# A change to a kernel

A Trainium2 kernel in raw Bass. Each change is traced through the code before it is run; then its result is given, and at the end why.

## The inputs

From the reference program:

~~~python
kernel_name = 'mk_hybrid_d1_jaxref_r8_65fd55'
~~~

The reference program's inputs, by name, type and shape:

~~~text
L0_attn_a_x: float32 [4, 1024, 128]
L0_attn_a_conv_w: float32 [128, 1, 4]
L0_attn_a_conv_b: float32 [128]
L0_attn_a_qk_w: float32 [256, 128]
L0_attn_a_v_w: float32 [256, 128]
L0_attn_a_g_w: float32 [256, 128]
L0_attn_a_g_b: float32 [256]
L0_attn_a_o_w: float32 [128, 256]
L0_attn_a_ln_g: float32 [128]
L0_attn_a_ln_b: float32 [128]
L0_attn_a_freqs: float32 [16, 16]
L0_attn_a_gamma: float32 [16, 1, 1]
L0_attn_b_Wq: float32 [128, 128]
L0_attn_b_Wk: float32 [128, 128]
L0_attn_b_Wv: float32 [128, 128]
L0_attn_b_Wo: float32 [128, 128]
L0_ffn_wqkv: float32 [2, 128, 1536]
L0_ffn_q_scale: float32 [2, 64]
L0_ffn_k_scale: float32 [2, 64]
L0_ffn_wo: float32 [2, 512, 128]
L0_ffn_ln_g: float32 [2, 128]
L0_ffn_ln_b: float32 [2, 128]
L0_ffn_w1: float32 [2, 128, 682]
L0_ffn_b1: float32 [2, 682]
L0_ffn_w2: float32 [2, 341, 128]
L0_ffn_b2: float32 [2, 128]
~~~

## The kernel

This version passes the check below. Parts that the changes do not touch are left out, as marked.

~~~python
import math
from contextlib import ExitStack
import concourse.bass as bass
from concourse import mybir
P = 128
NB, T = 4, 1024
NT = T // P
PAD = 4
EPS = 1e-5
F32 = mybir.dt.float32
BF16 = mybir.dt.bfloat16
ALU = mybir.AluOpType
ACT = mybir.ActivationFunctionType
AX_X = mybir.AxisListType.X
DEPTH = 2
NH, DH = 8, 64
INNER = NH * DH
NPAIR = NH // 2
WIN = 64
WK = P + WIN
HID_DIM = P * 4 * 2 // 3
NHC = 3
HC = -(-HID_DIM // NHC)
QUAD = 4
NQ = NH // QUAD
NSTEP = NB * NQ
LAG = 3
PR = 4
CT = 2
TABLES = CT + 1 + 10 * CT + 2
BH, BD = 16, 8
BG = 4
NG = NB * BH // BG
PARTS = 3
KS9 = PARTS * PARTS * BD
def hidden(j):
    return min(HC, HID_DIM - j * HC)
class Count:
    def __init__(self, sem, per, credit=0):
        self.sem, self.per, self.credit = sem, per, credit
    def at(self, g, k):
        return g * self.per + (self.credit + k)
def allocators(nc, ctx, prefix):
    def sb(name, shape, dt=F32):
        return ctx.enter_context(nc.sbuf_tensor(prefix + name, shape, dt))
    def ps(name, shape, dt=F32):
        return ctx.enter_context(nc.psum_tensor(prefix + name, shape, dt))
    def sem(name):
        return nc.alloc_semaphore(prefix + name)
    return sb, ps, sem
class Norm:
    N = 512
    def __init__(self, sb, sem, keep, chunks, banks, sq=None):
        self.keep, self.chunks, self.banks = keep, chunks, banks
        self.sq = sb("n_sq", [P, 2, self.N]) if sq is None else sq
        self.hc = sb("n_hc", [P, 2, self.N])
        self.rs = sb("n_rs", [P, 2, self.N])
        self.s_centred = sem("n_centred")
        self.s_squared = sem("n_squared")
        self.s_copied = sem("n_copied")
        self.s_var = sem("n_var")
        self.s_ln = sem("n_ln")
        self.s_rstd = sem("n_rstd")
        self.s_out = sem("n_out")
# ... lines 65 to 111 left out
def ffn_stage(nc, d, keep, stage):
    X, ident = keep["X"], keep["ident"]
    with nc.cleanup_on_exit(), ExitStack() as ctx:
        sb, ps, sem = allocators(nc, ctx, f"ffn{stage}_")
        Y = sb("Y", [P, 2, NB, PAD + T])
        U = sb("U", [P, NB, PAD + T])
        Wqkv = sb("Wqkv", [P, 3, INNER])
        Wo = sb("Wo", [P, NPAIR, P])
        W1 = sb("W1", [P, 2, NHC, HC])
        W2 = sb("W2", [HC, NHC, P])
        B1 = sb("B1", [HC, 2, NHC])
        B2 = sb("B2", [P, 1])
        LG = sb("LG", [P, 1])
        LB = sb("LB", [P, 1])
        QS = sb("QS", [P, 2, DH])
        rope = sb("rope", [P, 2, NT, 2, DH])
        rope0 = sb("rope0", [P, NT, 2, DH])
        masks = sb("masks", [P, NT, P], BF16)
        H1 = sb("H1", [P, NB, P])
        RAW = sb("RAW", [P, 2, 2, NH, DH])
        SQ = sb("SQ", [P, 2, NH, DH])
        SS = sb("SS", [P, 2 * NH])
        SC = sb("SC", [P, 2, 2 * NH])
        RN = sb("RN", [P, 2, 2 * NH])
        mhalf = sb("mhalf", [P, 2 * NH])
        T1 = sb("T1", [P, 2, 2, NH, DH])
        T2 = sb("T2", [P, 2, 2, NH, DH])
        QK = sb("QK", [P, 2, NPAIR, P])
        QT = sb("QT", [P, 2, NPAIR, 2, P])
        KT = sb("KT", [P, NB, NPAIR, WK])
        Vcur = sb("Vcur", [P, NB, INNER])
        Voff = sb("Voff", [P, NB, INNER])
        NM = sb("NM", [P, PR, QUAD])
        DEN = sb("DEN", [P, PR, QUAD])
        RDEN = sb("RDEN", [P, PR, QUAD])
        PB = sb("PB", [P, PR, QUAD, P])
        PT = sb("PT", [P, 2, QUAD, P])
        OT = sb("OT", [P, NPAIR, NB, P])
        H2 = sb("H2", [P, NB, P])
        HN = sb("HN", [P, NB * P])
        AG = sb("AG", [HC, 2, NHC, NB * P])
        proj_ps = [ps(f"proj{i}", [P, 512]) for i in range(2)]
        score_ps = [ps(f"score{i}", [P, 512]) for i in range(2)]
        turn_ps = [ps(f"turn{i}", [P, 512]) for i in range(2)]
        mlp_ps = [ps(f"mlp{i}", [P, 512]) for i in range(2)]
        norm = Norm(sb, sem, keep, NB * T // Norm.N, [proj_ps[0], proj_ps[1], score_ps[0], score_ps[1]],
                    sq=T1[:, 0, :, :, :].rearrange("p c h k -> p c (h k)"))
        SQ2, HC2, RS = norm.rs[:, 1, :], norm.hc[:, 0, :], norm.rs[:, 0, :]
        s_const, s_w, s_zero, s_scaled, s_added = (sem(n) for n in ("const", "w", "zero", "scaled", "added"))
        s_half = sem("half")
        count = lambda name, per, credit=0: Count(sem(name), per, credit)
        h1_low, h1_high = count("h1_low", 1), count("h1_high", 1)
        qk_proj, v_proj = count("qk_proj", 2 * NB), count("v_proj", NB, 1)
        raw = count("raw", 2 * NB)
        sumsq, clamped, rnorm = count("sumsq", NB, 1), count("clamped", NB, 1), count("rnorm", NB, 2)
        roped, rope_sum, qk = count("roped", NB, 2), count("rope_sum", NB), count("qk", NB, 2)
        qk_turned = count("qk_turned", 2 * NB, 1)
        qt, kshift, kt = count("qt", NB, 1), count("kshift", NB), count("kt", NB, NB)
        vshift, v_ready = count("vshift", NB), count("v_ready", NB, NB)
        scores, negmax, probs = count("scores", NSTEP, NSTEP), count("negmax", NSTEP), count("probs", NSTEP, 2)
        rden, normed = count("rden", NSTEP), count("normed", NSTEP)
        p_turned, pt = count("p_turned", NSTEP, PR), count("pt", NSTEP)
        o, ot = count("o", NSTEP, NSTEP), count("ot", NSTEP, 2)
        MLP_MM = 3 + 2 * NHC + 1
        mlp_mm = count("mlp_mm", MLP_MM, MLP_MM)
        u, h2 = count("u", 1), count("h2", 1)
        centred, squared = count("centred", 1), count("squared", 1)
        lnvar, rstd, hn = count("lnvar", 1), count("rstd", 1), count("hn", 2)
        gate, value = count("gate", NHC, 1), count("value", NHC)
        gelu, hid, ynext = count("gelu", 1), count("hid", 1), count("ynext", 1, NT)
        PROJ_USE = [("qt", 1), ("kt", 1), ("q", 2), ("k", 2), ("v", 2)]
        def proj_use(kind, b):
            place = next(i for i, use in enumerate(PROJ_USE) if use[0] == kind)
            return len(PROJ_USE) * (b - PROJ_USE[place][1]) + place
        def proj_bank(kind, b):
            return proj_ps[proj_use(kind, b) % 2]
        def wait_proj_bank(pe, kind, b, g):
            step, place = divmod(proj_use(kind, b) - 2, len(PROJ_USE))
            was, ahead = PROJ_USE[place]
            c = step + ahead
            if was in "qk":
                pe.wait_ge(raw.sem, raw.at(g, 2 * c + 1 + "qk".index(was)))
            elif was == "v":
                pe.wait_ge(v_ready.sem, v_ready.at(g, c + 1))
            elif was == "qt":
                pe.wait_ge(qt.sem, qt.at(g, c + 1))
            else:
                pe.wait_ge(kt.sem, kt.at(g, c + 1))
        MLP_AT = {(1, 0): 0, (1, 1): 1, (2, 0): 2, (2, 1): 3, (3, 0): 4, (3, 1): 5}
        def groups(eng, enter, attention, quad, mlp):
            def run(g, t, l, now, before, ahead):
                for b in range(NB):
                    if b == 2 and ahead:
                        attention("h1", 0, g + 1, t + 1, l)
                    for r in range(NQ):
                        if now or NQ * b + r < LAG:
                            quad(NQ * b + r, g, t, now, before)
                        name, to = (("turn", b + 1), ("proj", b + 2))[r]
                        if to < NB and now:
                            attention(name, to, g, t, l)
                        if to >= NB and ahead:
                            attention(name, to - NB, g + 1, t + 1, l)
                        if before and (b, r) in MLP_AT:
                            mlp(MLP_AT[b, r], g - 1, t - 1, l)
            with eng.Fori(0, DEPTH) as l:
                enter(l)
                g = l * NT
                attention("h1", 0, g, 0, l)
                attention("proj", 0, g, 0, l)
                attention("turn", 0, g, 0, l)
                attention("proj", 1, g, 0, l)
                run(g, 0, l, True, False, True)
                with eng.Fori(1, NT - 1) as t:
                    run(l * NT + t, t, l, True, True, True)
                run(l * NT + NT - 1, NT - 1, l, True, True, False)
                run(l * NT + NT, NT, l, False, True, False)
        def cols(t, late=0):
            return bass.ds(t * P + (PAD - late), P)
        NLOAD = 2 + 5 * NHC + 5 + 2
        block = ctx.enter_context(nc.Block())
        @block.sync
        def _(sp):
            sp.dma_start(masks[:, :, :], d["band"]).then_inc(s_const, 16)
            sp.wait_ge(s_zero, 2)
            with sp.Fori(0, DEPTH) as l:
                sp.wait_ge(ynext.sem, l * NT + NT)
                def load(dst, src):
                    sp.dma_start(dst, src).then_inc(s_w, 16)
                load(Wqkv[:, :, :], d["wqkv"][bass.ds(l, 1), :, :].rearrange("a k (c n) -> k (a c) n", c=3))
                load(Wo[:, :, :], d["wo"][bass.ds(l, 1), :, :].rearrange("a (q k) n -> k (a q) n", k=P))
                for j in range(NHC):
                    n = hidden(j)
                    for h in range(2):
                        at = h * HID_DIM + j * HC
                        load(W1[:, h, j, 0:n], d["w1"][bass.ds(l, 1), :, at:at + n].rearrange("a k n -> k (a n)"))
                        load(B1[0:n, h, j:j + 1], d["b1"][bass.ds(l, 1), at:at + n].rearrange("a n -> n a"))
                    load(W2[0:n, j, :], d["w2"][bass.ds(l, 1), j * HC:j * HC + n, :].rearrange("a k n -> k (a n)"))
                load(B2[:, :], d["b2"][bass.ds(l, 1), :].rearrange("a n -> n a"))
                load(LG[:, :], d["ln_g"][bass.ds(l, 1), :].rearrange("a n -> n a"))
                load(LB[:, :], d["ln_b"][bass.ds(l, 1), :].rearrange("a n -> n a"))
                load(QS[:, 0, :], d["q_scale"][bass.ds(l, 1), :].broadcast_to([P, DH]))
                load(QS[:, 1, :], d["k_scale"][bass.ds(l, 1), :].broadcast_to([P, DH]))
                load(rope0[:, :, :, :], d["rope"][0])
                sp.wait_ge(s_scaled, 3 * l + 1)
                load(rope0[:, :, :, :], d["rope"][1])
        @block.tensor
        def _(pe):
            norm.tensor(pe, lambda c: X[:, c * 512:(c + 1) * 512])
            pe.wait_ge(s_const, 16)
            pe.sem_inc(scores.sem, scores.credit)
            pe.sem_inc(v_proj.sem, v_proj.credit)
            pe.sem_inc(qk_turned.sem, qk_turned.credit)
            pe.sem_inc(p_turned.sem, p_turned.credit)
            pe.sem_inc(o.sem, o.credit)
            pe.sem_inc(mlp_mm.sem, mlp_mm.credit)
            def enter(l):
                pe.wait_ge(s_w, l * (16 * NLOAD) + 16 * NLOAD)
            def attention(name, n, g, t, l):
                if name == "proj":
                    b = n
                    if b == 0:
                        pe.wait_ge(h1_low.sem, h1_low.at(g, 1))
                        pe.wait_ge(h1_high.sem, h1_high.at(g, 1))
                    for c, kind in enumerate("qkv"):
                        wait_proj_bank(pe, kind, b, g)
                        done = v_proj if kind == "v" else qk_proj
                        pe.matmul(proj_bank(kind, b)[:, :], H1[:, b, :], Wqkv[:, c, :], start=True, stop=True)\
                          .then_inc(done.sem, 1)
                if name == "turn":
                    b = n
                    pe.wait_ge(qk.sem, qk.at(g, b + 1))
                    for c, kind in enumerate(("qt", "kt")):
                        wait_proj_bank(pe, kind, b, g)
                        bank = proj_bank(kind, b)
                        for p in range(NPAIR):
                            last = pe.transpose(bank[:, p * P:(p + 1) * P], QK[:, c, p, :], ident[:, :])
                        last.then_inc(qk_turned.sem, 1)
            def quad(n, g, t, now, before):
                if now:
                    s, b, r = n, n // NQ, n % NQ
                    if r == 0:
                        pe.wait_ge(qt.sem, qt.at(g, b + 1))
                        pe.wait_ge(kt.sem, kt.at(g, b + 1))
                    pe.wait_ge(probs.sem, probs.at(g, s - 1))
                    bank = score_ps[s % 2]
                    mask = masks[:, bass.ds(t, 1), :].broadcast_to([P, QUAD, P])
                    pe.matmul(bank[:, :], keep["identb"][:, :], mask, start=True, stop=True)
                    for i in range(QUAD):
                        p, e = (r * QUAD + i) // 2, i % 2
                        for w in range(2):
                            rows = slice(w * WIN, (w + 1) * WIN)
                            last = pe.matmul(bank[rows, i * P:(i + 1) * P], QT[:, b % 2, p, e, rows],
                                             KT[:, b, p, w * WIN:w * WIN + P], start=False,
                                             stop=True, skip_group_check=True)
                    last.then_inc(scores.sem, 1)
                s = n - (LAG - 1)
                if now if s >= 0 else before:
                    pe.wait_ge(normed.sem, normed.at(g, s + 1))
                    pe.wait_ge(ot.sem, ot.at(g, s - 1))
                    for i in range(QUAD):
                        last = pe.transpose(turn_ps[s % 2][:, i * P:(i + 1) * P], PB[:, s % PR, i, :], ident[:, :])
                    last.then_inc(p_turned.sem, 1)
                s = n - LAG
                if now if s >= 0 else before:
                    b, r = s % NSTEP // NQ, s % NQ
                    pe.wait_ge(pt.sem, pt.at(g, s + 1))
                    if r == 0:
                        pe.wait_ge(v_ready.sem, v_ready.at(g, s // NQ + 1))
                    for i in range(QUAD):
                        head, e = r * QUAD + i, i % 2
                        for w, V in enumerate((Voff, Vcur)):
                            at = (i // 2) * P + w * WIN
                            last = pe.matmul(turn_ps[s % 2][e * DH:(e + 1) * DH, at:at + WIN],
                                             V[:, b, head * DH:(head + 1) * DH],
                                             PT[:, s % 2, i, w * WIN:(w + 1) * WIN], start=True, stop=True)
                    last.then_inc(o.sem, 1)
            def mlp(n, g, t, l):
                bank = mlp_ps
                if n == 0:
                    pe.wait_ge(ot.sem, ot.at(g, NSTEP))
                    pe.wait_ge(gate.sem, gate.at(g - 1, NHC))
                    for p in range(NPAIR):
                        last = pe.matmul(bank[0][:, :], Wo[:, p, :], OT[:, p, :, :], start=(p == 0),
                                         stop=(p == NPAIR - 1))
                    last.then_inc(mlp_mm.sem, 1)
                if n == 1:
                    pe.wait_ge(h2.sem, h2.at(g, 1))
                    pe.wait_ge(ynext.sem, ynext.at(g - 1, 1))
                    pe.matmul(bank[1][:, :], keep["centre"][:, :], H2[:, :, :], start=True, stop=True)\
                      .then_inc(mlp_mm.sem, 1)
                if n == 2:
                    pe.wait_ge(squared.sem, squared.at(g, 1))
                    pe.wait_ge(u.sem, u.at(g, 1))
                    pe.matmul(bank[0][:, :], keep["mean"][:, :], SQ2, start=True, stop=True)\
                      .then_inc(mlp_mm.sem, 1)
                if n in (3, 4):
                    for j in ((0,) if n == 3 else range(1, NHC)):
                        if j == 0:
                            pe.wait_ge(hn.sem, hn.at(g, 2))
                            pe.wait_ge(centred.sem, centred.at(g, 1))
                            pe.wait_ge(lnvar.sem, lnvar.at(g, 1))
                        else:
                            pe.wait_ge(value.sem, value.at(g, j))
                        pe.matmul(bank[1][0:HC, :], W1[:, 0, j, :], HN[:, :], start=True, stop=True)\
                          .then_inc(mlp_mm.sem, 1)
                        if j:
                            pe.wait_ge(gate.sem, gate.at(g, j))
                        pe.matmul(bank[0][0:HC, :], W1[:, 1, j, :], HN[:, :], start=True, stop=True)\
                          .then_inc(mlp_mm.sem, 1)
                if n == 5:
                    pe.wait_ge(hid.sem, hid.at(g, 1))
                    pe.wait_ge(value.sem, value.at(g, NHC))
                    for j in range(NHC):
                        last = pe.matmul(bank[1][:, :], W2[:, j, :], AG[:, 0, j, :], start=(j == 0),
                                         stop=(j == NHC - 1))
                    last.then_inc(mlp_mm.sem, 1)
            groups(pe, enter, attention, quad, mlp)
        @block.scalar
        def _(act):
            norm.scalar(act)
            act.sem_inc(qt.sem, qt.credit)
            act.sem_inc(v_ready.sem, v_ready.credit)
            act.sem_inc(probs.sem, probs.credit)
            act.sem_inc(ot.sem, ot.credit)
            act.wait_ge(norm.s_out, norm.chunks)
            act.wait_ge(s_zero, 5)
            def enter(l):
                act.wait_ge(s_w, l * (16 * NLOAD) + 16 * NLOAD)
            def attention(name, n, g, t, l):
                if name == "h1":
                    act.wait_ge(ynext.sem, ynext.at(g - NT, 1))
                    act.wait_ge(v_proj.sem, v_proj.at(g, 0))
                    act.activation(H1[64:P, :, :], Y[64:P, bass.ds(l, 1), :, cols(t, 1)]
                                   .rearrange("p a b c -> p (a b) c"), ACT.Copy).then_inc(h1_high.sem, 1)
                if name == "proj":
                    b = n
                    act.wait_ge(sumsq.sem, sumsq.at(g, b))
                    act.wait_ge(roped.sem, roped.at(g, b - 1))
                    for c in range(2):
                        act.wait_ge(qk_proj.sem, qk_proj.at(g, 2 * b + c + 1))
                        bank = proj_bank("qk"[c], b)[:, :].rearrange("p (h e) -> p h e", e=DH)
                        act.activation(SQ[:, c, :, :], bank, ACT.Square)
                        act.activation(RAW[:, b % 2, c, :, :], bank, ACT.Copy).then_inc(raw.sem, 1)
                    act.wait_ge(v_proj.sem, v_proj.at(g, b + 1))
                    act.wait_ge(vshift.sem, vshift.at(g, b + 1))
                    bank = proj_bank("v", b)
                    act.activation(Vcur[:, b, :], bank[:, :], ACT.Copy)
                    act.activation(Voff[WIN:P, b, :], bank[0:WIN, :], ACT.Copy).then_inc(v_ready.sem, 1)
                if name == "turn":
                    b = n
                    act.wait_ge(qk_turned.sem, qk_turned.at(g, 2 * b + 1))
                    act.wait_ge(scores.sem, scores.at(g, NQ * (b - 1)))
                    bank = proj_bank("qt", b)[:, :].rearrange("p (q c) -> p q c", q=NPAIR)
                    act.activation(QT[0:DH, b % 2, :, 0, :], bank[0:DH], ACT.Copy)
                    act.activation(QT[DH:P, b % 2, :, 1, :], bank[DH:P], ACT.Copy).then_inc(qt.sem, 1)
            def quad(n, g, t, now, before):
                if now:
                    s = n
                    act.wait_ge(negmax.sem, negmax.at(g, s + 1))
                    act.wait_ge(p_turned.sem, p_turned.at(g, s - PR + 1))
                    for i in range(QUAD):
                        last = act.activation(PB[:, s % PR, i, :], score_ps[s % 2][:, i * P:(i + 1) * P],
                                              ACT.Exp, bias=NM[:, s % PR, i:i + 1],
                                              accum_out=DEN[:, s % PR, i:i + 1])
                    last.then_inc(probs.sem, 1)
                s = n - LAG
                if now if s >= 0 else before:
                    act.wait_ge(o.sem, o.at(g, s + 1))
                    if s == 0:
                        act.wait_ge(mlp_mm.sem, mlp_mm.at(g - 1, 1))
                    b, p = s % NSTEP // NQ, (s % NQ) * QUAD // 2
                    act.activation(OT[:, p:p + QUAD // 2, b, :],
                                   turn_ps[s % 2][:, 0:QUAD // 2 * P].rearrange("p (q c) -> p q c", c=P),
                                   ACT.Copy).then_inc(ot.sem, 1)
            def mlp(n, g, t, l):
                if n == 0:
                    act.wait_ge(u.sem, u.at(g, 1))
                    act.activation(H2[0:64, :, :], U[0:64, :, cols(t)], ACT.Copy)
                    act.activation(H2[64:P, :, :], U[64:P, :, cols(t, 1)], ACT.Copy).then_inc(h2.sem, 1)
                if n == 1:
                    act.wait_ge(centred.sem, centred.at(g, 1))
                    act.activation(SQ2, HC2, ACT.Square).then_inc(squared.sem, 1)
                if n == 2:
                    act.wait_ge(mlp_mm.sem, mlp_mm.at(g, 3))
                    act.activation(RS, mlp_ps[0][:, :], ACT.Ln, bias=keep["eps"][:, :]).then_inc(lnvar.sem, 1)
                    act.wait_ge(lnvar.sem, lnvar.at(g, 1))
                    act.activation(RS, RS, ACT.Exp, scale=-0.5).then_inc(rstd.sem, 1)
                if n in (3, 4):
                    for j in ((0,) if n == 3 else range(1, NHC)):
                        act.wait_ge(mlp_mm.sem, mlp_mm.at(g, 4 + 2 * j))
                        act.activation(AG[:, 0, j, :], mlp_ps[1][0:HC, :], ACT.Identity,
                                       bias=B1[:, 0, j:j + 1]).then_inc(value.sem, 1)
                if n == 4:
                    act.wait_ge(gate.sem, gate.at(g, NHC))
                    act.activation(AG[:, 1, :, :], AG[:, 1, :, :], ACT.Gelu).then_inc(gelu.sem, 1)
            groups(act, enter, attention, quad, mlp)
        @block.vector
        def _(dve):
            dve.memset(W1[:, :, :, :], 0.0).then_inc(s_zero, 1)
            dve.memset(W2[:, :, :], 0.0).then_inc(s_zero, 1)
            dve.memset(Y[:, :, :, 0:PAD], 0.0)
            dve.memset(U[:, :, 0:PAD], 0.0).then_inc(s_zero, 1)
            dve.memset(QT[:, :, :, :, :], 0.0)
            dve.memset(KT[:, :, :, :], 0.0).then_inc(s_zero, 1)
            dve.memset(B1[:, :, :], 0.0).then_inc(s_zero, 1)
            dve.memset(Vcur[:, :, :], 0.0)
            dve.memset(Voff[:, :, :], 0.0).then_inc(s_zero, 1)
            def fill(c, hc, rs):
                b, half = c // 2, c % 2
                return dve.tensor_tensor(Y[:, 0, b, PAD + half * 512:PAD + (half + 1) * 512], hc, rs, ALU.mult)
            norm.vector(dve, fill)
            dve.wait_ge(s_zero, 6)
            dve.wait_ge(norm.s_out, norm.chunks)
            for c in (sumsq, clamped, roped, qk, kt, gate, ynext):
                dve.sem_inc(c.sem, c.credit)
            def enter(l):
                dve.wait_ge(s_w, l * (16 * NLOAD) + 16 * (NLOAD - 1))
                spread = lambda a: a.unsqueeze(1).broadcast_to([P, NT] + list(a.shape[1:]))
                dve.tensor_tensor(rope[:, 0, :, :, :], rope0[:, :, :, :], spread(QS[:, :, :]), ALU.mult)\
                   .then_inc(s_scaled, 1)
                dve.wait_ge(s_w, l * (16 * NLOAD) + 16 * NLOAD)
                for h in range(2):
                    a, b = slice(32 * h, 32 * h + 32), slice(32 - 32 * h, 64 - 32 * h)
                    dve.tensor_tensor(rope[:, 1, :, :, a], rope0[:, :, :, a], spread(QS[:, :, b]), ALU.mult)\
                       .then_inc(s_scaled, 1)
                dve.wait_ge(s_scaled, 3 * l + 3)
            def attention(name, n, g, t, l):
                if name == "h1":
                    dve.wait_ge(ynext.sem, ynext.at(g - NT, 1))
                    dve.wait_ge(v_proj.sem, v_proj.at(g, 0))
                    dve.tensor_copy(H1[0:64, :, :], Y[0:64, bass.ds(l, 1), :, cols(t)]
                                    .rearrange("p a b c -> p (a b) c")).then_inc(h1_low.sem, 1)
                if name == "proj":
                    b = n
                    dve.wait_ge(v_ready.sem, v_ready.at(g - 1, b + 1))
                    dve.wait_ge(o.sem, o.at(g - 1, NQ * (b + 1)))
                    dve.tensor_copy(Voff[0:WIN, b, :], Vcur[WIN:P, b, :]).then_inc(vshift.sem, 1)
                    dve.wait_ge(kt.sem, kt.at(g - 1, b + 1))
                    dve.wait_ge(scores.sem, scores.at(g - 1, NQ * (b + 1)))
                    dve.tensor_copy(KT[:, b, :, 0:WIN], KT[:, b, :, P:WK]).then_inc(kshift.sem, 1)
                    dve.wait_ge(raw.sem, raw.at(g, 2 * b + 2))
                    dve.wait_ge(clamped.sem, clamped.at(g, b))
                    dve.reduce_sum(SS[:, :], SQ[:, :, :, :].rearrange("p c h e -> p (c h) e"), AX_X)\
                       .then_inc(sumsq.sem, 1)
                    tab = lambda k: rope[:, k, bass.ds(t, 1), :, :].rearrange("p a c e -> p (a c) e")
                    spread = lambda a: a.unsqueeze(2).broadcast_to([P, 2, NH, a.shape[-1]])
                    dve.wait_ge(qk.sem, qk.at(g, b - 1))
                    dve.tensor_tensor(T1[:, b % 2, :, :, :], RAW[:, b % 2, :, :, :], spread(tab(0)), ALU.mult)
                    dve.wait_ge(sumsq.sem, sumsq.at(g, b + 1))
                    dve.wait_ge(rnorm.sem, rnorm.at(g, b - 1))
                    dve.tensor_scalar(SC[:, b % 2, :], SS[:, :], 1e-24, None, ALU.max).then_inc(clamped.sem, 1)
                    for h in range(2):
                        a, c = slice(32 * h, 32 * h + 32), slice(32 - 32 * h, 64 - 32 * h)
                        last = dve.tensor_tensor(T2[:, b % 2, :, :, a], RAW[:, b % 2, :, :, c],
                                                 spread(tab(1)[:, :, a]), ALU.mult)
                    last.then_inc(roped.sem, 1)
                if name == "turn":
                    b = n
                    dve.wait_ge(rope_sum.sem, rope_sum.at(g, b + 1))
                    dve.wait_ge(rnorm.sem, rnorm.at(g, b + 1))
                    dve.wait_ge(qk_turned.sem, qk_turned.at(g, 2 * b))
                    dve.tensor_tensor(QK[:, :, :, :].rearrange("p c q (e k) -> p (c q e) k", k=DH),
                                      T1[:, b % 2, :, :, :].rearrange("p c h k -> p (c h) k"),
                                      RN[:, b % 2, :].unsqueeze(2).broadcast_to([P, 2 * NH, DH]), ALU.mult)\
                       .then_inc(qk.sem, 1)
                    dve.wait_ge(qk_turned.sem, qk_turned.at(g, 2 * b + 2))
                    dve.wait_ge(kshift.sem, kshift.at(g, b + 1))
                    dve.tensor_copy(KT[:, b, :, WIN:WK], proj_bank("kt", b)[:, :].rearrange("p (q c) -> p q c", q=NPAIR))\
                       .then_inc(kt.sem, 1)
            def quad(n, g, t, now, before):
                if now:
                    s = n
                    dve.wait_ge(scores.sem, scores.at(g, s + 1))
                    dve.tensor_reduce(NM[:, s % PR, :], score_ps[s % 2][:, :].rearrange("p (i k) -> p i k", i=QUAD),
                                      AX_X, ALU.max, negate=True).then_inc(negmax.sem, 1)
                s = n - 1
                if now if s >= 0 else before:
                    dve.wait_ge(probs.sem, probs.at(g, s + 1))
                    dve.reciprocal(RDEN[:, s % PR, :], DEN[:, s % PR, :]).then_inc(rden.sem, 1)
                s = n - (LAG - 1)
                if now if s >= 0 else before:
                    dve.wait_ge(p_turned.sem, p_turned.at(g, s + 1))
                    dve.tensor_copy(PT[:, s % 2, :, :].rearrange("p i k -> p (i k)"), turn_ps[s % 2][:, :])\
                       .then_inc(pt.sem, 1)
            def mlp(n, g, t, l):
                if n == 0:
                    dve.wait_ge(mlp_mm.sem, mlp_mm.at(g, 1))
                    dve.tensor_tensor(U[:, :, cols(t)], mlp_ps[0][:, :].rearrange("p (b c) -> p b c", b=NB),
                                      Y[:, bass.ds(l, 1), :, cols(t)].rearrange("p a b c -> p (a b) c"), ALU.add)\
                       .then_inc(u.sem, 1)
                if n == 1:
                    dve.wait_ge(mlp_mm.sem, mlp_mm.at(g, 2))
                    dve.tensor_copy(HC2, mlp_ps[1][:, :]).then_inc(centred.sem, 1)
                if n == 2:
                    dve.wait_ge(centred.sem, centred.at(g, 1))
                    dve.wait_ge(rstd.sem, rstd.at(g, 1))
                    dve.tensor_tensor(HN[:, :], HC2, RS, ALU.mult).then_inc(hn.sem, 1)
                    dve.wait_ge(hn.sem, hn.at(g, 1))
                    dve.tensor_scalar(HN[:, :], HN[:, :], LG[:, :], LB[:, :], ALU.mult, ALU.add)\
                       .then_inc(hn.sem, 1)
                if n in (3, 4):
                    for j in ((0,) if n == 3 else range(1, NHC)):
                        dve.wait_ge(mlp_mm.sem, mlp_mm.at(g, 5 + 2 * j))
                        dve.tensor_scalar(AG[:, 1, j, :], mlp_ps[0][0:HC, :], B1[:, 1, j:j + 1], None, ALU.add)\
                           .then_inc(gate.sem, 1)
                if n == 4:
                    dve.wait_ge(gelu.sem, gelu.at(g, 1))
                    dve.wait_ge(value.sem, value.at(g, NHC))
                    dve.tensor_tensor(AG[:, 0, :, :], AG[:, 0, :, :], AG[:, 1, :, :], ALU.mult).then_inc(hid.sem, 1)
                if n == 5:
                    other = l * -1 + 1
                    dve.wait_ge(mlp_mm.sem, mlp_mm.at(g, MLP_MM))
                    dve.scalar_tensor_tensor(
                        out=Y[:, bass.ds(other, 1), :, cols(t)].rearrange("p a b c -> p (a b) c"),
                        in0=mlp_ps[1][:, :].rearrange("p (b c) -> p b c", b=NB), scalar=B2[:, 0:1],
                        in1=U[:, :, cols(t)], op0=ALU.add, op1=ALU.add).then_inc(ynext.sem, 1)
            groups(dve, enter, attention, quad, mlp)
            dve.wait_ge(ynext.sem, ynext.at(DEPTH * NT - 1, 1))
            for b in range(NB):
# ... lines 571 to 574 left out
        def _(pool):
            pool.memset(mhalf[:, :], -0.5).then_inc(s_half, 1)
            pool.wait_ge(s_half, 1)
            pool.sem_inc(rnorm.sem, rnorm.credit)
            def attention(name, n, g, t, l):
                if name == "proj":
                    b = n
                    pool.wait_ge(clamped.sem, clamped.at(g, b + 1))
                    pool.tensor_tensor(RN[:, b % 2, :], SC[:, b % 2, :], mhalf[:, :], ALU.pow).then_inc(rnorm.sem, 1)
                    pool.wait_ge(roped.sem, roped.at(g, b + 1))
                    pool.tensor_tensor(T1[:, b % 2, :, :, :], T1[:, b % 2, :, :, :], T2[:, b % 2, :, :, :], ALU.add)\
                        .then_inc(rope_sum.sem, 1)
            def quad(n, g, t, now, before):
                s = n - 1
                if now if s >= 0 else before:
                    pool.wait_ge(rden.sem, rden.at(g, s + 1))
                    pool.tensor_tensor(PB[:, s % PR, :, :], PB[:, s % PR, :, :],
                                       RDEN[:, s % PR, :].unsqueeze(2).broadcast_to([P, QUAD, P]), ALU.mult)\
                        .then_inc(normed.sem, 1)
            groups(pool, lambda l: None, attention, quad, lambda *a: None)
def attn_a_stage(nc, d, keep):
    X, ident = keep["X"], keep["ident"]
    with nc.cleanup_on_exit(), ExitStack() as ctx:
        sb, ps, sem = allocators(nc, ctx, "attn_a_")
        XIN = sb("XIN", [P, NB * NT, P])
        XN = sb("XN", [P, NB, PAD + T])
# ... lines 601 to 615 left out
        XC = sb("XC", [P, T])
        SQ = sb("SQ", [P, T])
        RAW = sb("RAW", [P, T])
        RN = sb("RN", [P, T])
        Q = sb("Q", [P, PAD + T])
        A = sb("A", [P, T])
        G = sb("G", [P, T])
        M = sb("M", [P, T])
        OUT = sb("OUT", [P, CT, T])
        bank = [ps(f"bank{i}", [P, 512]) for i in range(8)]
# ... lines 626 to 629 left out
        count = lambda name, per, credit=0: Count(sem(name), per, credit)
# ... lines 631 to 639 left out
        NWA = 14
        block = ctx.enter_context(nc.Block())
        @block.sync
        def _(sp):
            for b in range(NB):
                sp.dma_start(XIN[:, b * NT:(b + 1) * NT, :], d["x"][b].rearrange("(t p) c -> p t c", p=P)).then_inc(s_x, 16)
            for n in ("ident", "centre", "mean", "eps", "identb"):
                sp.dma_start(keep[n][:, :], d[n]).then_inc(s_x, 16)
# ... lines 648 to 687 left out
            def product(banks, weights, source):
                for h in range(2):
                    last = pe.matmul(banks[h][:, :], weights, source[:, h * 512:(h + 1) * 512], start=True, stop=True)
                return last
# ... lines 692 to 719 left out
        def both(banks):
            return banks
# ... lines 722 to 733 left out
            def halves(dst, banks, func, **more):
                for h in range(2):
                    last = act.activation(dst[:, h * 512:(h + 1) * 512], banks[h][:, :], func, **more)
                return last
# ... lines 738 to 767 left out
        def _(dve):
# ... lines 769 to 771 left out
            def fill(c, hc, rs):
                b, half = c // 2, c % 2
                return dve.tensor_tensor(XN[:, b, PAD + half * 512:PAD + (half + 1) * 512], hc, rs, ALU.mult)
# ... lines 775 to 779 left out
            BIG = 1.5 * 2.0 ** 23
# ... lines 781 to 783 left out
                def done(ins):
                    nonlocal k
                    k += 1
                    ins.then_inc(s_trig, 1)
                    dve.wait_ge(s_trig, k)
# ... lines 789 to 880 left out
def wait(eng, sem, value):
    if not isinstance(value, int) or value > 0:
        eng.wait_ge(sem, value)
def attn_b_stage(nc, d, keep):
    X = keep["X"]
    with nc.cleanup_on_exit(), ExitStack() as ctx:
        sb, ps, sem = allocators(nc, ctx, "attn_b_")
        XN = sb("XN", [P, NB, T])
        XB = sb("XB", [P, T])
        W = sb("W", [P, 4, P])
# ... lines 891 to 894 left out
        R = sb("R", [P, T])
        RP = sb("RP", [P, 2, PARTS, T], BF16)
        VB = sb("VB", [P, NG, NT, BG, BD + 1])
        VQ = sb("VQ", [P, BG, NT, BD + 1])
        QS = sb("QS", [KS9 + PARTS, BG, T], BF16)
        KS = sb("KS", [KS9 + PARTS, BG, T], BF16)
        ones = sb("ones", [PARTS, BG, T], BF16)
        NX = sb("NX", [P, 2, 2, NT])
        NM = sb("NM", [P, 2, NT])
        NP = sb("NP", [P, 2, PARTS, NT], BF16)
        NR = sb("NR", [P, 2, NT])
        zeros = sb("zeros", [P, NT])
        MT = sb("MT", [PARTS * NT, 2, P], BF16)
        PT = sb("PT", [P, 4, T])
        OS = sb("OS", [BD + 1, 2, T])
        OA = sb("OA", [P, 2, T])
        DA = sb("DA", [P, 2, T])
# ... lines 912 to 914 left out
        qk_dram = nc.dram_tensor("attn_b_qk_parts", (2, PARTS, NB * P, T), BF16, kind="Internal").ap()
        o_dram = nc.dram_tensor("attn_b_o", (NB * BH, BD + 1, T), F32, kind="Internal").ap()
        norm = Norm(sb, sem, keep, NB * T // 512, [o_ps[0], o_ps[1], s1_ps[0], s1_ps[1]])
        s_w, s_set, s_zeros = sem("w"), sem("set"), sem("zeros")
        count = lambda name, per: Count(sem(name), per)
# ... lines 920 to 924 left out
        UNITS = 13
        TURN = 3
# ... lines 927 to 936 left out
        CHUNKS = [(i, c) for i in reversed(range(NT)) for c in range(i // 4 + 1)]
        SLOTS = [1, 1, 1, 1, 1, 1, 2, 2, 2, 1]
        assert len(CHUNKS) == UNITS - 1 and sum(SLOTS) == UNITS
        def over_groups(eng, step, last=NG):
            for h in range(BG):
                step(0, h, True, h >= 1, h >= 2)
            with eng.Fori(1, last) as n:
                for h in range(BG):
                    step(n, h, True, True, True)
        def over_sequences(eng, work):
            work(0)
            with eng.Fori(1, NB) as b:
                work(b)
        def chunk_keys(i, c):
            return c * 512, min((c + 1) * 512, (i + 1) * P)
        block = ctx.enter_context(nc.Block())
        @block.sync
        def _(sp):
# ... lines 955 to 962 left out
            def store_parts(b):
                for w in range(2):
                    sp.wait_ge(p3.sem, p3.at(b, w + 1))
                    sp.dma_start(qk_dram[w][:, bass.ds(b * P, P), :].rearrange("a c t -> c a t"), RP[:, w, :, :])\
                      .then_inc(s_parts_out[w], 16)
# ... lines 968 to 970 left out
            def load(n, h):
                rows = bass.ds(n * (BG * BD) + h * BD, BD)
                for a in range(PARTS):
                    at = slice(a * PARTS * BD, (a + 1) * PARTS * BD)
                    q = qk_dram[0][a, rows, :].unsqueeze(0).broadcast_to([PARTS, BD, T])
                    k = qk_dram[1][:, rows, :]
                    sp.dma_start(QS[at, h, :], q).then_inc(s_load[h], 16)
                    sp.dma_start(KS[at, h, :], k).then_inc(s_load[h], 16)
            for h in range(BG):
                load(0, h)
            def step(n, h, s1, turn, s2, ahead=True):
                k = (h - 1) % BG
                if turn:
                    sp.wait_ge(s1_read.sem, s1_read.at(n, UNITS * h + TURN + 1))
                    sp.dma_start(QS[KS9:KS9 + PARTS, k, :], MT[:, k % 2, :]).then_inc(s_rows[k], 16)
                if s2:
                    k = (h - 2) % BG
                    if ahead:
                        sp.wait_ge(s2_mm.sem, s2_mm.at(n, NT * (h - 1)))
                        load(n + (h - 2 - k) // BG + 1, k)
# ... lines 991 to 994 left out
            for h in range(BG):
                step(NG - 1, h, True, True, True, ahead=h < 2)
            step(NG, 0, False, True, True, ahead=False)
            step(NG, 1, False, False, True, ahead=False)
            for i in range(2):
                sp.wait_ge(s_stored[i], 16 * NG * BG // 2)
# ... lines 1001 to 1008 left out
        def _(pe):
# ... lines 1010 to 1028 left out
            def max_unit(n, h, u):
                i, c = CHUNKS[u if u < TURN else u - 1]
                lo, hi = chunk_keys(i, c)
                bank = s1_ps[(UNITS * h + u) % 2]
                wait(pe, s1_read.sem, s1_read.at(n, UNITS * h + u - 1))
                diagonal = hi == (i + 1) * P
                if diagonal:
                    pe.matmul(bank[:, hi - lo - P:hi - lo], keep["identb"][:, :], causal[:, 0, :], start=True,
                              stop=True)
                pe.matmul(bank[:, 0:hi - lo], QS[0:KS9, h, i * P:(i + 1) * P], KS[0:KS9, h, lo:hi],
                          start=not diagonal, stop=True, skip_group_check=True).then_inc(s1_mm.sem, 1)
            def turn_unit(n, h):
                bank = s1_ps[(UNITS * h + TURN) % 2]
                k = (h - 1) % BG
                wait(pe, s1_read.sem, s1_read.at(n, UNITS * h + TURN - 1))
                pe.wait_ge(parts.sem, parts.at(n, 4 * h))
                pe.matmul(bank[0:PARTS * NT, 0:P], NP[:, k % 2, :, :].rearrange("p a i -> p (a i)"),
                          keep["identb"][:, :], start=True, stop=True).then_inc(s1_mm.sem, 1)
# ... lines 1047 to 1059 left out
            def value_unit(n, h, j):
                k = (h - 2) % BG
                if j == 0:
                    wait(pe, o_read.sem, o_read.at(n, 2 * (h - 2)))
                    pe.wait_ge(vq.sem, vq.at(n, h - 1))
                pe.wait_ge(probs.sem, probs.at(n, NT * (h - 2) + j + 1))
                for half in range(j // 4, 2):
                    lo, hi = max(j * P, half * 512), (half + 1) * 512
                    last = pe.matmul(o_ps[half][0:BD + 1, lo - half * 512:512], VQ[:, k, j, :],
                                     PT[:, j % 4, lo - j * P:hi - j * P], start=(j == 0), stop=(j % 4 == 3),
                                     skip_group_check=True)
                last.then_inc(pv.sem, 1)
            def step(n, h, s1, turn, s2):
                if s1:
                    pe.wait_ge(s_load[h], 96 * (n + 1))
# ... lines 1075 to 1078 left out
                for slot, units in enumerate(SLOTS):
                    if s2 and slot < NT:
                        exp_unit(n, h, slot)
                    for u in range(u, u + units):
                        if u == TURN:
                            if turn:
                                turn_unit(n, h)
                            elif s1:
# ... lines 1087 to 1090 left out
                    u += 1
                    if s2 and slot >= 2:
                        value_unit(n, h, slot - 2)
            over_groups(pe, step)
# ... lines 1095 to 1105 left out
        def _(act):
            norm.scalar(act)
            def split(b):
                for w in range(2):
                    act.wait_ge(rsum.sem, rsum.at(b, w + 1))
                    wait(act, s_parts_out[w], 16 * b)
                    act.activation(RP[:, w, 0, :], R[:, :], ACT.Copy).then_inc(p1.sem, 1)
                    act.wait_ge(r1.sem, r1.at(b, w + 1))
                    act.activation(RP[:, w, 1, :], R[:, :], ACT.Copy).then_inc(p2.sem, 1)
            over_sequences(act, split)
            def step(n, h, s1, turn, s2):
                if not s2:
                    return
                def copy_out(half):
                    act.wait_ge(pv.sem, pv.at(n, NT * (h - 2) + 4 * half + 4))
                    if half == 0:
                        wait(act, s_stored[h % 2], 32 * n + 16 * (h // 2 - 1))
                    act.activation(OS[:, h % 2, half * 512:(half + 1) * 512], o_ps[half][0:BD + 1, :], ACT.Copy)\
                       .then_inc(o_read.sem, 1)
# ... lines 1125 to 1136 left out
        def _(dve):
# ... lines 1138 to 1173 left out
            dve.wait_ge(v_copied.sem, NB)
            def step(n, h, s1, turn, s2):
                if s1:
                    wait(dve, pv.sem, pv.at(n, NT * (h - 3)))
# ... lines 1178 to 1183 left out
                for u in range(UNITS):
                    bank = s1_ps[(UNITS * h + u) % 2]
                    if u == TURN:
                        if turn:
                            k = (h - 1) % BG
                            dve.wait_ge(s1_mm.sem, s1_mm.at(n, UNITS * h + u + 1))
# ... lines 1190 to 1195 left out
                    elif s1:
                        i, c = CHUNKS[u if u < TURN else u - 1]
                        lo, hi = chunk_keys(i, c)
                        dve.wait_ge(s1_mm.sem, s1_mm.at(n, UNITS * h + u + 1))
# ... lines 1200 to 1220 left out
        def _(pool):
            pool.memset(zeros[:, :], 0.0).then_inc(s_zeros, 1)
            pool.wait_ge(norm.s_out, norm.chunks)
            def fetch(b):
                wait(pool, v_mm.sem, v_mm.at(b, 0))
                pool.tensor_copy(XB[:, :], XN[:, bass.ds(b, 1), :].rearrange("p a t -> p (a t)")).then_inc(xb.sem, 1)
            over_sequences(pool, fetch)
            pool.wait_ge(s_zeros, 1)
            def step(n, h, s1, turn, s2):
                i = h % 2
                pool.wait_ge(maxima.sem, maxima.at(n, h + 1))
# ... lines 1232 to 1243 left out
def output_stage(nc, out, keep):
    X, ident = keep["X"], keep["ident"]
    with nc.cleanup_on_exit(), ExitStack() as ctx:
        sb, ps, sem = allocators(nc, ctx, "out_")
        O = sb("O", [P, NB * NT, P])
        bank = [ps(f"bank{i}", [P, 512]) for i in range(4)]
        s_turned, s_copied, s_stored = sem("turned"), sem("copied"), sem("stored")
        N = NB * NT // 4
        block = ctx.enter_context(nc.Block())
        @block.tensor
        def _(pe):
            for n in range(N):
                if n >= 4:
                    pe.wait_ge(s_copied, n - 3)
                for i in range(4):
                    at = (4 * n + i) * P
                    last = pe.transpose(bank[n % 4][:, i * P:(i + 1) * P], X[:, at:at + P], ident[:, :])
                last.then_inc(s_turned, 1)
        @block.vector
        def _(dve):
            for n in range(N):
                dve.wait_ge(s_turned, n + 1)
                dve.tensor_copy(O[:, 4 * n:4 * n + 4, :].rearrange("p t c -> p (t c)"), bank[n % 4][:, :])\
                   .then_inc(s_copied, 1)
        @block.sync
        def _(sp):
            for n in range(N):
                sp.wait_ge(s_copied, n + 1)
                b, t = n // 2, n % 2 * 4
                sp.dma_start(out[b, t * P:(t + 4) * P, :].rearrange("(t p) c -> p t c", p=P),
                             O[:, 4 * n:4 * n + 4, :]).then_inc(s_stored, 16)
            sp.wait_ge(s_stored, 16 * N)
def network(nc, d, out):
    part = lambda name: {k[len(name) + 1:]: v for k, v in d.items() if k.startswith(name + "_")}
    shared = part("shared")
    with ExitStack() as ctx:
        sb = lambda name, shape, dt=F32: ctx.enter_context(nc.sbuf_tensor(name, shape, dt))
        keep = {"X": sb("X", [P, NB * T]), "ident": sb("ident", [P, P]), "identb": sb("identb", [P, P], BF16),
                "mean": sb("mean", [P, P]), "centre": sb("centre", [P, P]), "eps": sb("eps", [P, 1])}
        attn_a_stage(nc, {**shared, **part("attn_a")}, keep)
        ffn_stage(nc, {**shared, **part("ffn")}, keep, 0)
        attn_b_stage(nc, {**shared, **part("attn_b")}, keep)
        ffn_stage(nc, {**shared, **part("ffn")}, keep, 1)
        output_stage(nc, out, keep)
def causal_masks(np):
    low = np.tril(np.ones((P, P), bool))
    return np.where(np.stack([low, low.T], 1), 0.0, -3e38)
def band_masks(np):
    q = np.arange(P)[:, None]
    k = np.arange(P)[None, :] - WIN + q // WIN * WIN
    m = np.repeat(np.where((k <= q) & (q <= k + WIN), 0.0, -3e38)[:, None, :], NT, 1)
    m[:, 0, :] = np.where(k >= 0, m[:, 0, :], -3e38)
    return m
def xpos_tables(np):
    half = np.arange(0, DH, 2, dtype=np.float32)
    inv_freq = np.float32(1.0) / np.float32(10000.0) ** (half / np.float32(DH))
    t = np.arange(T, dtype=np.float32)
    freqs = (t[:, None] * inv_freq[None, :]).astype(np.float64)
    base = ((half + np.float32(0.4 * DH)) / np.float32(1.4 * DH)).astype(np.float64)
    scale = base[None, :] ** ((t - T // 2) / (WIN // 2)).astype(np.float64)[:, None]
    out = np.zeros((2, T, 2, DH))
    for i, s in enumerate((8.0 * scale, 1.0 / scale)):
        out[0, :, i] = np.concatenate([np.cos(freqs) * s] * 2, 1)
        out[1, :, i] = np.concatenate([-np.sin(freqs) * s, np.sin(freqs) * s], 1)
    return out.reshape(2, NT, P, 2, DH).transpose(0, 2, 1, 3, 4).astype(np.float32)
def rope_tables(np):
    dim = np.arange(0, BD, 2, dtype=np.float32)
    inv_freq = np.float32(1.0) / np.float32(10000.0) ** (dim / np.float32(BD))
    angle = (np.arange(T, dtype=np.float32)[None, :] * inv_freq[:, None]).astype(np.float64)
    angle = np.tile(np.repeat(angle, 2, 0), (BH, 1))
    sign = np.where(np.arange(P) % 2, 1.0, -1.0)[:, None]
    cos, sin = np.cos(angle), np.sin(angle) * sign
    s = 1.0 / np.sqrt(np.float64(BD))
    return np.stack([cos * s, sin * s, cos, sin], 1).astype(np.float32)
def kernel(**inputs):
# ... lines 1319 to 1363 left out
    for name, value in arrays.items():
        feeds[f"in_{name}_dram"] = np.ascontiguousarray(value)
        d[name] = nc.dram_tensor(f"in_{name}_dram", value.shape, mybir.dt.from_np(value.dtype),
                                 kind="ExternalInput").ap()
    out = nc.dram_tensor("out_0_dram", (NB, T, P), F32, kind="ExternalOutput").ap()
    network(nc, d, out)
    return run_bass_kernel_spmd(nc, [feeds], core_ids=[0]).results[0]["out_0_dram"]
~~~

## The check

Each version is built for the chip and then run in the instruction-level simulator with its race detector on. The run must end, and the outputs must be finite and agree with the reference within bounds. A version can fail by a data race, a semaphore race, a deadlock, NaN or inf, wrong values, a read of memory that it has not written, or a refusal by the build. The simulator fills memory that was never written with NaN and refuses most reads of bytes that still belong to an earlier tile.

## Change 1, to the kernel above

~~~diff
--- before.py
+++ after.py
@@ -166,7 +166,7 @@
         sumsq, clamped, rnorm = count("sumsq", NB, 1), count("clamped", NB, 1), count("rnorm", NB, 2)
         roped, rope_sum, qk = count("roped", NB, 2), count("rope_sum", NB), count("qk", NB, 2)
         qk_turned = count("qk_turned", 2 * NB, 1)
-        qt, kshift, kt = count("qt", NB, 1), count("kshift", NB), count("kt", NB, NB)
+        qt, kshift, kt = count("qt", NB, 2), count("kshift", NB), count("kt", NB, NB)
         vshift, v_ready = count("vshift", NB), count("v_ready", NB, NB)
         scores, negmax, probs = count("scores", NSTEP, NSTEP), count("negmax", NSTEP), count("probs", NSTEP, 2)
         rden, normed = count("rden", NSTEP), count("normed", NSTEP)
@@ -179,7 +179,7 @@
         lnvar, rstd, hn = count("lnvar", 1), count("rstd", 1), count("hn", 2)
         gate, value = count("gate", NHC, 1), count("value", NHC)
         gelu, hid, ynext = count("gelu", 1), count("hid", 1), count("ynext", 1, NT)
-        PROJ_USE = [("qt", 1), ("kt", 1), ("q", 2), ("k", 2), ("v", 2)]
+        PROJ_USE = [("q", 2), ("k", 2), ("v", 2), ("qt", 1), ("kt", 1)]
         def proj_use(kind, b):
             place = next(i for i, use in enumerate(PROJ_USE) if use[0] == kind)
             return len(PROJ_USE) * (b - PROJ_USE[place][1]) + place
@@ -201,25 +201,27 @@
         def groups(eng, enter, attention, quad, mlp):
             def run(g, t, l, now, before, ahead):
                 for b in range(NB):
-                    if b == 2 and ahead:
-                        attention("h1", 0, g + 1, t + 1, l)
                     for r in range(NQ):
                         if now or NQ * b + r < LAG:
                             quad(NQ * b + r, g, t, now, before)
-                        name, to = (("turn", b + 1), ("proj", b + 2))[r]
-                        if to < NB and now:
-                            attention(name, to, g, t, l)
-                        if to >= NB and ahead:
-                            attention(name, to - NB, g + 1, t + 1, l)
+                        for name, to in (("proj", b + 2), ("turn", b + 1)) if r == 0 else ():
+                            if to < NB and now:
+                                alone = name == "turn" and b + 2 >= NB and not ahead
+                                attention("turn_alone" if alone else name, to, g, t, l)
+                            if to >= NB and ahead:
+                                attention(name, to - NB, g + 1, t + 1, l)
                         if before and (b, r) in MLP_AT:
                             mlp(MLP_AT[b, r], g - 1, t - 1, l)
+                    if b == 1 and ahead:
+                        attention("h1", 0, g + 1, t + 1, l)
             with eng.Fori(0, DEPTH) as l:
                 enter(l)
                 g = l * NT
                 attention("h1", 0, g, 0, l)
                 attention("proj", 0, g, 0, l)
+                attention("first", 0, g, 0, l)
+                attention("proj", 1, g, 0, l)
                 attention("turn", 0, g, 0, l)
-                attention("proj", 1, g, 0, l)
                 run(g, 0, l, True, False, True)
                 with eng.Fori(1, NT - 1) as t:
                     run(l * NT + t, t, l, True, True, True)
@@ -277,11 +279,18 @@
                         done = v_proj if kind == "v" else qk_proj
                         pe.matmul(proj_bank(kind, b)[:, :], H1[:, b, :], Wqkv[:, c, :], start=True, stop=True)\
                           .then_inc(done.sem, 1)
-                if name == "turn":
+                if name == "first":
+                    pe.wait_ge(raw.sem, raw.at(g, 2))
+                    pe.wait_ge(v_ready.sem, v_ready.at(g, 1))
+                if name in ("turn", "turn_alone"):
                     b = n
                     pe.wait_ge(qk.sem, qk.at(g, b + 1))
                     for c, kind in enumerate(("qt", "kt")):
-                        wait_proj_bank(pe, kind, b, g)
+                        if name == "turn":
+                            wait_proj_bank(pe, kind, b, g)
+                        else:
+                            was = (kt, qt)[c]
+                            pe.wait_ge(was.sem, was.at(g, b))
                         bank = proj_bank(kind, b)
                         for p in range(NPAIR):
                             last = pe.transpose(bank[:, p * P:(p + 1) * P], QK[:, c, p, :], ident[:, :])
@@ -397,7 +406,7 @@
                     bank = proj_bank("v", b)
                     act.activation(Vcur[:, b, :], bank[:, :], ACT.Copy)
                     act.activation(Voff[WIN:P, b, :], bank[0:WIN, :], ACT.Copy).then_inc(v_ready.sem, 1)
-                if name == "turn":
+                if name in ("turn", "turn_alone"):
                     b = n
                     act.wait_ge(qk_turned.sem, qk_turned.at(g, 2 * b + 1))
                     act.wait_ge(scores.sem, scores.at(g, NQ * (b - 1)))
@@ -505,7 +514,7 @@
                         last = dve.tensor_tensor(T2[:, b % 2, :, :, a], RAW[:, b % 2, :, :, c],
                                                  spread(tab(1)[:, :, a]), ALU.mult)
                     last.then_inc(roped.sem, 1)
-                if name == "turn":
+                if name in ("turn", "turn_alone"):
                     b = n
                     dve.wait_ge(rope_sum.sem, rope_sum.at(g, b + 1))
                     dve.wait_ge(rnorm.sem, rnorm.at(g, b + 1))
~~~

### Trace

1. The diff, hunk by hunk.
 - `qt` credit goes from 1 to 2.
 - `PROJ_USE` becomes q, k, v (ahead 2), qt, kt (ahead 1). This rotates the use of `proj_ps[0..1]`.
 - `run` issues proj b+2 and then turn b+1, both at r = 0, instead of turn at r = 0 and proj at r = 1. The h1 call moves from the start of b = 2 to the end of b = 1. The preamble becomes h1, proj 0, first, proj 1, turn 0.
 - The tensor queue gains a `first` branch with two waits, and `turn_alone` with its own bank waits.
 - The scalar and vector queues accept `turn_alone`.

2. Uses are numbered 5*(b-ahead)+place.
 - Tile start: q0,k0,v0 = -10,-9,-8; q1,k1,v1 = -5,-4,-3; qt0,kt0 = -2,-1.
 - Then q2,k2,v2 = 0,1,2; qt1,kt1 = 3,4; q3,k3,v3 = 5,6,7; qt2,kt2 = 8,9.
 - Next tile's q,k,v of b=0 = 10..12; qt3,kt3 = 13,14; its b=1 = 15..17; its qt0,kt0 = 18,19.
 - A tile has 20 uses, an even number, so `% 2` gives the same bank whether an index is counted as -10 or 10.
 - Issue order in `run`: b=0 proj 2, turn 1; b=1 proj 3, turn 2; b=2 proj 0', turn 3; b=3 proj 1', turn 0'. This matches the numbering exactly.

3. Does each use wait on the reader of the use two before, in the steady state?
 - q2 (0): -2 is qt with c=0, so `qt.at(g,1)`. k2: `kt.at(g,1)`. v2: q with c=2, so `raw.at(g,5)`.
 - qt1 (3): k2, `raw.at(g,6)`. kt1: v2, `v_ready.at(g,3)`. q3: `qt.at(g,2)`.
 - q0' called with g+1: -12 gives place 3, step -3, c=-2, so `qt.at(g+1,-1)`, which is qt2 of tile g (use 8, bank 0). k0': `kt.at(g+1,-1)`, kt2, bank 1.
 - qt3 (13): k with c=4, `raw.at(g,10)` = `raw.at(g+1,2)`. kt3: `v_ready.at(g,5)` = `v_ready.at(g+1,1)`.
 Every bank is released by its last reader.

4. Are the credits right at g=0? `qt.at(0,-1)` = 2-1 = 1 and `qt.at(0,0)` = 2, for q0 and q1; `act.sem_inc(qt.sem, qt.credit)` supplies 2. `kt.at(0,-1)` = 3 and `kt.at(0,0)` = 4 against credit 4. At g=8 the q1 wait is 32+2 = 34, the total after 32 turns. All other `qt` waits use the same `at`, so they shift together, and every increment of `qt` is on the scalar queue. No count is off.

5. The preamble skips uses -7,-6, so q1 and k1 need other guards. q1 is in bank 1, last held by k0; k1 is in bank 0, last held by v0. `first` waits `raw.at(g, 2)` (k0 read) and `v_ready.at(g, 1)` (v0 read). Both come from the scalar queue's proj 0, whose matmuls PE has already issued. v1 then waits `raw.at(g,3)`, qt0 `raw.at(g,4)`, kt0 `v_ready.at(g,2)`. The skipped pair is covered.

6. The last tile of a layer has no proj 0' between turn 2 and turn 3. At b=2, `alone` is true (`b + 2 >= NB and not ahead`). qt3 = 13 is bank 1, whose previous holder is kt2 (9); kt3 = 14 is bank 0, previous holder qt2 (8). `was = (kt, qt)[c]` with `at(g, b)`, b=3, demands kt of 0..2 and then qt of 0..2: the right pair, crossed correctly. At b=1 turn 2 is not alone, since proj 3 really runs before it.

7. Is layer 1's q0 in bank 0 after kt3 a hole? Its own wait asks only for qt2. However PE, at quad 6 of tile 7, already passed `pe.wait_ge(kt.sem, kt.at(g, b + 1))` and the `qt` twin with b=3, so kt3 (bank 0) and qt3 (bank 1) had been read. For g=0, the norm's use of these banks is closed by h1: vector and scalar wait `norm.s_out` before h1, and PE waits both h1 counters.

8. Proj now runs one step further ahead of turn, so double buffers need checking. DVE order is proj b-1, turn b-2, proj b.
 - T1[b%2]: `qk.at(g, b - 1)` means turns up to b-2 have read it.
 - RN[b%2]: pool rewrites it after `clamped.at(g, b + 1)`, and that DVE increment follows the same qk wait, so turn b-2 has read RN.
 - T2[b%2]: turn b-2 waited `rope_sum.at(g,b-1)`.
 - SC: `rnorm.at(g, b - 1)`. RAW: scalar waits `roped.at(g, b - 1)`. SQ: `sumsq.at(g, b)`.
 - QK is single, guarded by `qk_turned.at(g, 2 * b)`; only turns touch it, in order.
 Two slots are enough: when proj b rewrites a slot, item b-2 is finished, and item b-1, still awaiting its turn, is in the other slot.

9. Does an earlier proj make DVE wait for something later? Proj is moved from after quad 2b+1 to after quad 2b. It waits `o.at(g - 1, NQ * (b + 1))`.
 - proj 0' after quad 4 needs o of s=0,1. PE quad 4 issues s=1.
 - proj 1' after quad 6 needs s up to 3. PE quad 6 issues s=3; it needs pt 3 (DVE quad 5), ot up to 2 (ACT quad 5) and normed 4 (pool quad 5).
 - proj 2 after quad 0 needs s up to 5 of the previous tile; quad 0 does s=-3, which is 5. proj 3 after quad 2 needs s=7; quad 2 does s=-1.
 The slack is gone, but each wait still points to an earlier position. `scores.at(g-1, ...)` is met earlier still. At g=0 the values are covered by credits of 8.

10. Cycles inside a slot. In proj, PE q needs ACT turn b-2, k needs DVE turn b-2, and v needs raw from q; ACT needs vshift, the first DVE act of the slot; DVE then needs raw. In turn b, DVE needs pool's proj b, PE needs qk and ACT's proj b+1, then ACT and DVE copy. Each dependency runs one way. Quad 2b needs turn b, issued at b-1, r=0, or in the previous tile at b=3. `mlp` 0 at (1,0) needs ot s=7, done at ACT quad 2, before it in order.

11. QT and H1. ACT turn b waits `scores.at(g, NQ * (b - 1))`, which frees QT[b%2] from b-2; those scores precede its place. h1 at the end of b=1 is the same place as the start of b=2; `v_proj.at(g, 0)` with g+1 demands v3 of tile g, which PE issues at b=1, r=0. Vcur and Voff are still written after vshift.

12. Do the new names reach every queue? `turn_alone` is accepted by PE, ACT and DVE; pool acts only on proj. `first` acts only on PE. The operands of every instruction keep their shapes and memories.

13. Forecast: the version should pass. The riskiest new access is q1 and k1 writing the proj banks where uses -7,-6 do not exist; `pe.wait_ge(raw.sem, raw.at(g, 2))` and the `v_ready` wait beside it close it. The tightest dependency, proj 1' on o of s=3, is met by quad 6 on the tensor queue.

Verdict before the run: it passes the check (chance of passing: 93 in 100).

### Result

The version passed the check.

## Why change 1 passed

A near version failed with a data race:

~~~text
PsumBankConflict: PSUM bank conflict (core 0): Activation READ(ffn0_proj1) and the earlier PE WRITE(ffn0_proj1) both use PSUM bank 1, partitions 0-31, and nothing orders them: the earlier instruction is PE instruction #164 and engine Activation is only synchronized with PE instructions through #162.
Prior Instruction I-952 :  PE Matmult wait:S[ffn0_qt]>=R[PE_tmp_949] out=[dt.float32@ffn0_proj1_set:[[512, 128], [1, 512]]] in=[dt.float32@ffn0_Wqkv_set:[[1536, 128], [1, 512]], dt.float32@ffn0_H1_set+128:[[512, 128], [1, 128]]] start_tensor_calc=True stop_tensor_calc=True tile_size=(128, 128) tile_position=(0, 0)  update:S[ffn0_qk_proj]++1
[cut]
~~~

From that version to this one (the hunks that bear on the fault; 4 others are left out):

~~~diff
--- before.py
+++ after.py
@@ -219,4 +220,5 @@
                 attention("h1", 0, g, 0, l)
                 attention("proj", 0, g, 0, l)
+                attention("first", 0, g, 0, l)
                 attention("proj", 1, g, 0, l)
                 attention("turn", 0, g, 0, l)
@@ -278,9 +280,16 @@
                         pe.matmul(proj_bank(kind, b)[:, :], H1[:, b, :], Wqkv[:, c, :], start=True, stop=True)\
                           .then_inc(done.sem, 1)
-                if name == "turn":
+                if name == "first":
+                    pe.wait_ge(raw.sem, raw.at(g, 2))
+                    pe.wait_ge(v_ready.sem, v_ready.at(g, 1))
+                if name in ("turn", "turn_alone"):
                     b = n
                     pe.wait_ge(qk.sem, qk.at(g, b + 1))
                     for c, kind in enumerate(("qt", "kt")):
-                        wait_proj_bank(pe, kind, b, g)
+                        if name == "turn":
+                            wait_proj_bank(pe, kind, b, g)
+                        else:
+                            was = (kt, qt)[c]
+                            pe.wait_ge(was.sem, was.at(g, b))
                         bank = proj_bank(kind, b)
                         for p in range(NPAIR):
~~~

The change puts proj 1 straight after proj 0 and before turn 0, so the uses numbered -7 and -6 (qt and kt) never happen in the preamble. For q1, `wait_proj_bank` still looks two uses back, finds qt, and asks for `qt.at(g, 0)`, which at g = 0 the credit alone meets. The real previous holder of bank 1 is k0, use -9, whose reader is ScalarE. In the passing version `pe.wait_ge(raw.sem, raw.at(g, 2))` under `first` makes PE wait until k0 has been copied out. `v_ready.at(g, 1)` does the same for k1 over v0 in bank 0.

The near version lacks `first`. Its message shows a matmul waiting on `ffn0_qt`, reading `H1` at +128 and `Wqkv` without offset: q1, writing `ffn0_proj1`. ScalarE is synchronized with PE only through #162; counting back from q1 at #164 over v0 makes #162 likely k0. The reader is thus likely k0's `ACT.Square` or `ACT.Copy`. Message and PSUM page give the same rule: two engines may not use one bank and quadrant unordered.

`turn_alone` closes another place (not run): in a layer's last tile, qt3 would otherwise wait `raw.at(g, 10)`, which only the next layer supplies.

On a chip. No chip run of this version is shown, and a pass in the simulator leaves that open.

The trace in hindsight. The forecast was right. Step 5 decided it: it named the skipped uses -7 and -6, the true previous holders k0 (bank 1) and v0 (bank 0), and both waits under `first`. The near version's message fits the k0 and q1 half: it names q1, and k0 follows from the count. Step 6 found the crossed pair, kt2 before qt3 and qt2 before kt3, and recounts correctly. The recount of the use numbers, the 34 at g = 8, and the o and ot positions in step 9 agrees with the code. The pass settles, for the simulator, the doubt of step 9 about lost slack and the cycle question of step 10. Only step 7's sentence on the norm's banks rested on left-out lines, since the body of `Norm` is not printed.

To carry over. When a change reorders a rotation of PSUM banks whose waits are computed from the previous use's number, list the uses that the preamble and the last tile skip, and check that each write there waits for the bank's actual last reader.
